# A change to a kernel

A Trainium2 kernel in raw Bass for eight cores. Each change is traced through the code before it is run; then its result is given, and at the end why.

## The inputs

The reference program's inputs, by name, type and shape, before any split over the cores:

~~~text
x: float32 [32, 100, 256]
ctx_1024: float32 [32, 361, 256]
mask_BxS2_if1: int32 [32, 361]
g_xattn: float32 [2]
g_ffn: float32 [2]
L0_xattn_Wq: float32 [256, 256]
L0_xattn_bq: float32 [256]
L0_xattn_Wk: float32 [256, 256]
L0_xattn_bk: float32 [256]
L0_xattn_Wv: float32 [256, 256]
L0_xattn_bv: float32 [256]
L0_xattn_Wo: float32 [256, 256]
L0_xattn_bo: float32 [256]
L0_ffn_w_gate: float32 [768, 256]
L0_ffn_w_up: float32 [768, 256]
L0_ffn_w_down: float32 [256, 768]
L1_xattn_wq: float32 [256, 256]
L1_xattn_wk: float32 [256, 256]
L1_xattn_wv: float32 [256, 256]
L1_xattn_wo: float32 [256, 256]
L1_xattn_rel_bias: float32 [32, 16]
L1_ffn_weight: float32 [256, 256]
~~~

## The kernel

This version passes the check below. Parts that the changes do not touch are left out, as marked.

~~~python
from contextlib import ExitStack, contextmanager
import concourse.bass as bass
from concourse import mybir
F32 = mybir.dt.float32
BF16 = mybir.dt.bfloat16
F32R = mybir.dt.float32r
I32 = mybir.dt.int32
I16 = mybir.dt.int16
U16 = mybir.dt.uint16
ALU = mybir.AluOpType
ACT = mybir.ActivationFunctionType
AX_X = mybir.AxisListType.X
RMAX = bass.bass_isa.ReduceOp.max
CORES = 8
B, T, D = 32, 100, 256
OWN = B // CORES
S = 361
H, DK = 16, 16
DV = DK + 1
C = D // 128
FF = 768
FC = FF // 128
BL = 32
G = 4
NG = B // G
GT = G * T
KC = 121
NKC = 3
# ... lines 29 to 34 left out
HALF = 8
LINE = NKC * KC + T - 1
@contextmanager
def semaphores(nc, prefix):
    taken = []
    def sem(name):
        taken.append(nc.alloc_semaphore(name=prefix + name))
        return taken[-1]
# ... lines 43 to 45 left out
def wait_from_one(eng, semaphore, value):
    if value > 0:
        eng.wait_ge(semaphore, value)
def split_product(nc, out, left, right, chunks):
    terms = [(c, a, b) for c in range(chunks) for a, b in ((0, 0), (0, 1), (1, 0))]
    for n, (c, a, b) in enumerate(terms):
        last = nc.tensor.matmul(out, left[a](c), right[b](c), start=(n == 0), stop=(n == len(terms) - 1))
    return last
# ... lines 54 to 57 left out
def load_stack(eng, tile, parts, order, t, loaded):
    row = 0
    for first, n in order:
        eng.dma_start(tile[row * DK:(row + n) * DK, :, :].rearrange("r h n -> r (h n)"),
                      parts[t, first:first + n, :, :].rearrange("p (d h) n -> (p d) (h n)", h=H)).then_inc(loaded, 16)
# ... lines 63 to 65 left out
def stage_setup0(nc, ap, dram, keep, x_first, c_first):
    with ExitStack() as ctx:
        sb = lambda n, s, d=F32: ctx.enter_context(nc.sbuf_tensor(n, s, d))
        sem = ctx.enter_context(semaphores(nc, "s_"))
        causal = sb("causal_f", [T + 1, 2, T])
# ... lines 71 to 77 stand in the diff
            (keep["ident"][:, :], ap["ident"]), (causal[:, :, :], ap["causal"]), (io[:, :], ap["ones_ident"]),
            (keep["mask"][:, :], ap["mask"]),
            (gate_in[:, 0:2], ap["g_xattn"].rearrange("(a n) -> a n", a=1).to_broadcast([128, 2])),
            (gate_in[:, 2:4], ap["g_ffn"].rearrange("(a n) -> a n", a=1).to_broadcast([128, 2])),
            (keep["select"][STACK:STACK + 2 * HALF, :], ap["select"]),
            (keep["bq"][:, :], ap["bq"]),
# ... lines 84 to 90 stand in the diff
        with nc.Block() as block:
            @block.sync
            def _(sp):
# ... lines 94 to 97 left out
            def _(pe):
# ... lines 99 to 101 left out
            def _(act):
                act.dma_start(onehot[:, :], ap["onehot"]).then_inc(line_loaded, 16)
                for dst, src in loads[1::2]:
                    act.dma_start(dst, src).then_inc(loaded, 16)
# ... lines 106 to 111 stand in the diff
                dve.wait_ge(loaded, 16 * len(loads))
# ... lines 113 to 121 stand in the diff
            @block.gpsimd
            def _(pool):
                nc.gpsimd.memset(keep["neg_half"][:, :], -0.5).then_inc(built, 1)
                nc.gpsimd.memset(keep["absmax"][:, :], 0.0).then_inc(built, 1)
# ... lines 126 to 135 left out
def weight_scales(dve, w4, n, ready):
    WMAX, STEPS = 7.0, 3
    name = w4["names"][n]
    scale, inv = w4["scale"][name][:, :], w4["inv"][name][:, :]
    blocks = w4["q"][name][:, :].rearrange("p (b i) -> p b i", i=BL)
    dve.tensor_reduce(scale, blocks, AX_X, ALU.max, apply_absolute_value=True).then_inc(ready, 1)
# ... lines 142 to 144 left out
    dve.reciprocal(inv, scale).then_inc(ready, 1)
def quantise_weights(pool, w4, k, scaled, chain):
# ... lines 147 to 155 left out
    if step == 0:
        done = pool.tensor_tensor(blocks, blocks, wide(w4["inv"]), ALU.mult)
    elif step == 1:
        done = pool.tensor_scalar(q, q, ROUND, ROUND, ALU.add, ALU.subtract)
    elif step == 2:
        done = pool.tensor_scalar(q, q, -WMAX - 1.0, WMAX, ALU.max, ALU.min)
# ... lines 162 to 170 stand in the diff
    w_names = w4["names"]
    w_blocks = {n: [(r, c) for c in range(C) for r in range(FC)] if n != "w_down" else
                [(c, r) for r in range(FC) for c in range(C)] for n in w_names}
    w_jobs = [(n, s, w_blocks[n][s:s + 4]) for n in w_names for s in range(0, C * FC, 4)]
    W_FIRST = PIECES * NG
    OWN_FIRST = W_FIRST + len(w_jobs)
# ... lines 177 to 179 left out
    BY_ACT = lambda j: W_FIRST <= j < OWN_FIRST or j < W_FIRST and j % PIECES in (X0, X1)
    TAIL = S - 2 * KC
    with ExitStack() as ctx:
        sb = lambda n, s, d=F32: ctx.enter_context(nc.sbuf_tensor("b_" + n, s, d))
        ps = lambda n, s: ctx.enter_context(nc.psum_tensor("b_" + n, s, F32))
        sem = ctx.enter_context(semaphores(nc, "b_"))
# ... lines 186 to 205 stand in the diff
        top = SC[:, 0, 4 * T:4 * T + HALF]
        ST = [ps(f"ST{n}", [128, 512]) for n in range(3)]
        PJ = ps("PJ", [128, 512])
        OP, M_ = ps("O", [128, 512]), ps("M", [128, 512])
        x_loaded = [sem(f"x_loaded{u}") for u in range(XSLOTS)]
        c_loaded, k_stored, q_stored, ks_loaded, qs_loaded = [[sem(f"{n}{u}") for u in range(2)] for n in (
            "c_loaded", "k_stored", "q_stored", "ks_loaded", "qs_loaded")]
        pad_loaded, stored = [[sem(f"{n}{u}") for u in range(SLOTS)] for n in ("pad_loaded", "stored")]
        (piece_mm, hi_ready, rest_ready, mid_ready, lo_ready, v_ready, turned, stats0, aggr0, var_eps0, rstd0_ready, xn0_ready,
         w_loaded, ones) = [sem(n) for n in (
             "piece_mm", "hi", "rest", "mid", "lo", "v", "turned", "stats0", "aggr0", "var_eps0", "rstd0", "xn0", "w_loaded",
             "ones")]
        (zeroed, pads_built, selected, s_mm, top_ready, high_ready, minus_ready, m_mm, m_ready, st_mm, p_ready, pv_mm,
         o_ready, oT_mm, rsum_ready, on_ready, onT_mm, onT_ready, y_mm, xb_ready, x1_ready, stats, aggr, var_eps,
         rstd_ready, xn_ready, xnT_mm, xnT_ready, absmax) = [sem(n) for n in (
             "zeroed", "pads_built", "selected", "s_mm", "top", "high", "minus", "m_mm", "m", "st_mm", "p", "pv_mm",
             "o", "oT_mm", "rsum", "on", "onT_mm", "onT", "y_mm", "xb", "x1", "stats", "aggr", "var_eps",
             "rstd", "xn", "xnT_mm", "xnT", "absmax")]
# ... lines 224 to 229 stand in the diff
        def w_done(t):
            return sum(3 if n % G > 1 else 1 for n in range(W_START, t))
        def bank(j):
            return ([PJ] + ST)[j % 4] if j < AHEAD else PJ
        def wait_emptied(eng, j):
# ... lines 235 to 241 stand in the diff
                if i in (OK0, OK1):
                    eng.wait_ge(rest_ready, 4 * NG + 2 * n + i - OK0 + 1)
                else:
                    eng.wait_ge(v_ready, 2 * NG + 2 * n + i - OV0 + 1)
            elif i in (V0, V1):
                eng.wait_ge(v_ready, 2 * g + i - V0 + 1)
            else:
                eng.wait_ge(rest_ready, 4 * g + {K0: 1, K1: 2, Q0: 3, Q1: 4}[i])
# ... lines 250 to 261 left out
        with nc.Block() as block:
            @block.sync
            def _(sp):
# ... lines 265 to 368 left out
                for u in range(SLOTS):
                    sp.wait_ge(stored[u], 16 * sum((2 if t < OWN else 1) for t in range(u, B - G, SLOTS)))
# ... lines 371 to 374 left out
                    sp.wait_ge(v1_stored[u], 16 * 2 * OWN // 2)
                sp.wait_ge(line_stored, 16)
# ... lines 377 to 386 stand in the diff
                    wait_emptied(pe, j - 4 if 4 <= j < AHEAD else max((n for n in range(j) if bank(n) is out), default=-1))
                    if j >= OWN_FIRST:
                        n, i = divmod(j - OWN_FIRST, OWN_PIECES)
                        if i == OK0:
                            pe.wait_ge(w1_loaded, 2 * 16)
                            pe.wait_ge(c_loaded[n % 2], 16 * C * ((NG + n + 1) // 2))
                        own = own_view(c[n % 2])
                        if i in (OK0, OK1):
                            for h in range(C):
                                last = nc.tensor.matmul(out[:, 0:S], wk1[:, h, (i - OK0) * 128:(i - OK0 + 1) * 128],
                                                        own[:, h, :], start=(h == 0), stop=(h == C - 1))
                        else:
                            for a in range(2 if i == OV0 else 1):
                                first = (2 * (i - OV0) + a) * KC
                                rows = min(KC, S - first)
                                for h in range(C):
                                    last = nc.tensor.matmul(out[0:rows, a * D:(a + 1) * D], own[:, h, first:first + rows],
                                                            wv1[:, h, :], start=(h == 0), stop=(h == C - 1))
                    elif j >= W_FIRST:
                        n, s, blocks = w_jobs[j - W_FIRST]
                        pe.wait_ge(w_chain, W_STEPS // len(w_names) * (w_names.index(n) + 1))
                        width = D if n != "w_down" else FF
                        for a, (r, cc) in enumerate(blocks):
                            last = transpose(nc, out[:, a * 128:(a + 1) * 128],
# ... lines 411 to 424 stand in the diff
                            last = transpose(nc, out[:, b * T:(b + 1) * T], xn0[:, b, (i - X0) * 128:(i - X0 + 1) * 128],
# ... lines 426 to 432 stand in the diff
                                     start=True, stop=False, skip_group_check=True)
                    for j in range(4):
                        last = nc.tensor.matmul(out[0:T, j * T:(j + 1) * T], left(heads + j), right(heads + j),
                                                start=False, stop=True, skip_group_check=True)
                    return last
                def batch(t):
                    return (t // G) % 2, slice(t % G * T, (t % G + 1) * T)
                def scores(t, h):
# ... lines 441 to 444 left out
                    if h == 0:
                        pe.wait_ge(pad_loaded[t % SLOTS], 2 * 16 * (t // SLOTS + 1))
                    wait_from_one(pe, top_ready, 2 * t + h)
                    for a in range(2):
                        last = masked(SC[:, a, :], keep["ones_ident"][:, :], pad_rhs[t % SLOTS], HALF * h + 4 * a,
# ... lines 450 to 458 left out
                def shifted(t, r):
# ... lines 460 to 463 left out
                    masked(ST[n % len(ST)], pad_lhs[t % SLOTS][:, :], keep["causal_rhs"], QUARTER * r,
                           lambda head: ks[u][:, head, cols], lambda head: qs[u][:, head, cols]).then_inc(st_mm, 1)
                def weighted_v(t, h):
                    pe.wait_ge(p_ready, 4 * t + 2 * h + 2)
                    if h == 0:
                        wait_from_one(pe, o_ready, t)
                        pe.wait_ge(v_ready, 2 * (t // G) + t % G // 2 + 1)
# ... lines 471 to 477 stand in the diff
                def turn_o(t):
                    pe.wait_ge(o_ready, t + 1)
                    wait_from_one(pe, x1_ready, t)
                    for g in range(4):
                        last = transpose(nc, M_[0:T, g * 128:(g + 1) * 128], o_sb[:, g * T:(g + 1) * T],
                                         keep["ident"][:, :])
                    last.then_inc(oT_mm, 1)
                def turn_rows(src, ready, t, first, done):
                    pe.wait_ge(ready, t + 1)
                    for cc in range(C):
                        last = transpose(nc, M_[:, first + cc * T:first + (cc + 1) * T], src[:, cc * 128:(cc + 1) * 128],
# ... lines 489 to 500 stand in the diff
                for j in range(AHEAD - 4, AHEAD):
                    wait_emptied(pe, j)
# ... lines 503 to 506 left out
                for t in range(B + 2):
                    main, ahead, tail, behind = t < B, t < B - 1, 0 < t <= B, t > 1
# ... lines 509 to 541 left out
            def _(act):
                def high(j, parts, m, bias, done_by):
# ... lines 544 to 551 left out
                def normalise(g):
                    act.wait_ge(rstd0_ready, g + 1)
                    wait_from_one(act, piece_mm, PIECES * (g - 1) + X1 + 1)
                    for b in range(G):
                        nc.scalar.activation(xn0[:, b, :], x[g % XSLOTS][:, b, :], ACT.Identity, bias=off0[:, b:b + 1],
                                             scale=rstd0[:, b:b + 1]).then_inc(xn0_ready, 1)
                def piece(j):
# ... lines 559 to 565 left out
                    if j >= OWN_FIRST:
                        n, i = divmod(j - OWN_FIRST, OWN_PIECES)
                        if i in (OK0, OK1):
                            act.wait_ge(piece_mm, j + 1)
# ... lines 570 to 573 left out
                            nc.scalar.copy(kp[n % 2][:, 0, i - OK0, 0:S], bank(j)[:, 0:S]).then_inc(hi_ready, 1)
                        elif i == OV0:
                            act.wait_ge(rest_ready, 4 * NG + 2 * n + 2)
                            nc.scalar.copy(kp[n % 2][:, 1, :, 0:S], krest[:, :, 0:S]).then_inc(mid_ready, 1)
                    elif j >= W_FIRST:
                        n, s, blocks = w_jobs[j - W_FIRST]
                        act.wait_ge(piece_mm, j + 1)
                        nc.scalar.copy(ffw[n][:, s * 128:(s + 4) * 128], bank(j)[:, :]).then_inc(turned, 1)
                    elif i in (K0, K1):
# ... lines 583 to 589 stand in the diff
                    act.wait_ge(m_mm, 2 * t + h + 1)
                    for b in range(2):
                        nc.scalar.copy(qs[t // G % 2][STACK:ROWS, HALF * h + 4 * b:HALF * h + 4 * b + 4,
                                                      t % G * T:(t % G + 1) * T],
                                       ST[(4 * t + 2 * h) % len(ST)][STACK:ROWS, 4 * T:5 * T]
                                       .rearrange("p (a n) -> p a n", a=1).to_broadcast([2 * HALF, 4, T])).then_inc(m_ready, 1)
                def exps(t, r):
                    n = 4 * t + r
                    act.wait_ge(st_mm, n + 1)
                    wait_from_one(act, pv_mm, 2 * (t - 1) + r // 2 + 1)
                    nc.scalar.activation(p[r][:, :, :].rearrange("p j n -> p (j n)"), ST[n % len(ST)][0:T, 0:4 * T],
                                         ACT.Exp).then_inc(p_ready, 1)
                def select(u, heads):
# ... lines 603 to 608 stand in the diff
                    piece(j)
                place_minus(0, 0)
                for t in range(B + 2):
                    main, ahead, tail, behind = t < B, t < B - 1, 0 < t <= B, t > 1
# ... lines 613 to 617 left out
                    if tail:
                        act.wait_ge(pv_mm, 2 * t)
                        nc.scalar.copy(o_sb[:, :], OP[:, 0:4 * T]).then_inc(o_ready, 1)
                    between(t, 1, piece)
                    if behind:
                        act.wait_ge(rstd_ready, t - 1)
                        wait_from_one(act, xnT_mm, t - 2)
                        nc.scalar.activation(xn[:, :], x1[(t - 2) % SLOTS][:, :], ACT.Identity, bias=off[:, 0:1],
                                             scale=rstd[:, 0:1]).then_inc(xn_ready, 1)
                    if ahead:
                        place_minus(t + 1, 0)
                    if main:
# ... lines 630 to 645 stand in the diff
                        nc.scalar.copy(w_gate[0][:, :], ffw["w_gate"][:, :]).then_inc(w_high, 1)
                    if t < 4:
                        heads = slice(4 * t, 4 * t + 4)
# ... lines 649 to 656 stand in the diff
                dve.memset(OP[:, :], 0.0).then_inc(zeroed, 1)
                def below(j, parts, m, bias, rest, n):
                    g = j // PIECES
                    dve.wait_ge(hi_ready, 4 * g + 2 * n + m + 1)
                    wait_from_one(dve, lo_ready, 2 * (g - 1) + n + 1)
                    dve.scalar_tensor_tensor(out=rest[:, m, :], in0=bank(j)[:, 0:GT], scalar=keep[bias][:, m:m + 1],
                                             in1=parts[g % 2][:, 0, m, :], op0=ALU.add, op1=ALU.subtract)\
                        .then_inc(rest_ready, 1)
                def normalise(g, i):
                    rows = x[g % XSLOTS]
                    if i < 2:
                        wait_from_one(dve, x_loaded[g % XSLOTS], 16 * ((g + XSLOTS - 1) // XSLOTS))
                        for b in range(2 * i, 2 * i + 2):
                            dve.bn_stats(st0[:, b, :], rows[:, b, :]).then_inc(stats0, 1)
# ... lines 671 to 678 left out
                def piece(j):
                    if j >= OWN_FIRST:
                        n, i = divmod(j - OWN_FIRST, OWN_PIECES)
                        if i in (OK0, OK1):
                            dve.wait_ge(hi_ready, 4 * NG + 2 * n + i - OK0 + 1)
                            dve.wait_ge(lo_ready, 2 * NG + n)
                            dve.tensor_tensor(krest[:, i - OK0, 0:S], bank(j)[:, 0:S], kp[n % 2][:, 0, i - OK0, 0:S],
                                              ALU.subtract).then_inc(rest_ready, 1)
                        else:
                            dve.wait_ge(pv_mm, 2 * G * (NG - 2))
                            dve.wait_ge(piece_mm, j + 1)
                            wait_from_one(dve, v1_stored[n % 2], 16 * 2 * (n // 2))
                            rows, a = (KC, slice(0, 2)) if i == OV0 else (TAIL, slice(2, 3))
                            dve.tensor_copy(va[n % 2][0:rows, a, :, 0:DK], bank(j)[0:rows, 0:(a.stop - a.start) * D]
                                            .rearrange("p (a h d) -> p a h d", h=H, d=DK)).then_inc(v_ready, 1)
                    g, i = divmod(j, PIECES)
                    if g >= NG:
                        return
                    if i in (K0, K1):
                        below(j, kp, i - K0, "bk", krest, 0)
# ... lines 699 to 713 stand in the diff
                        normalise(g + 1, i)
                def whole(j):
                    piece(j)
                    next_rows(j)
                def greatest(t, h):
# ... lines 719 to 726 left out
                    dve.tensor_scalar(minus[:, 0:HALF], top, -1.0, None, ALU.mult).then_inc(high_ready, 1)
                    dve.wait_ge(high_ready, n + 1)
                    dve.scalar_tensor_tensor(out=minus[:, HALF:2 * HALF], in0=top, scalar=-1.0,
                                             in1=minus[:, 0:HALF], op0=ALU.mult, op1=ALU.subtract).then_inc(minus_ready, 1)
# ... lines 731 to 736 left out
                oT = M_[0:T, :].rearrange("p (h d) -> p h d", d=32)
                for t in range(B + 2):
                    main, ahead, tail, behind = t < B, t < B - 1, 0 < t <= B, t > 1
                    if behind:
                        v = (t - 2) % SLOTS
                        dve.wait_ge(y_mm, t - 1)
                        dve.wait_ge(xb_ready, t - 1)
                        if t - 2 - SLOTS < OWN:
                            wait_from_one(dve, stored[v], 16 * 2 * (t - 2 - v) // SLOTS)
                        dve.scalar_tensor_tensor(out=x1[v][:, :], in0=M_[0:T, 0:D], scalar=keep["gates"][0:T, 0:1],
                                                 in1=xb[v][:, :], op0=ALU.mult, op1=ALU.add).then_inc(x1_ready, 1)
                        dve.wait_ge(x1_ready, t - 1)
                        wait_from_one(dve, xn_ready, t - 2)
                        dve.bn_stats(st[:, :], x1[v][:, :]).then_inc(stats, 1)
# ... lines 751 to 756 left out
                    several = 2 * t >= W_FIRST - AHEAD
# ... lines 758 to 760 left out
                    if tail:
                        dve.wait_ge(oT_mm, t)
                        dve.reciprocal(rsum[:, :], oT[:, :, DK]).then_inc(rsum_ready, 1)
# ... lines 764 to 773 left out
                    if behind:
                        dve.wait_ge(xn_ready, t - 1)
# ... lines 776 to 781 stand in the diff
                        weight_scales(dve, w4, W_SCALES.index(t), w_scaled)
                    if t == B - 1:
                        dve.wait_ge(w_high, 1)
                        dve.tensor_tensor(w_gate[1][:, :], ffw["w_gate"][:, :], w_gate[0][:, :], ALU.subtract)\
                            .then_inc(w_low, 1)
            @block.gpsimd
            def _(pool):
# ... lines 789 to 808 left out
                def piece(j):
                    g, i = divmod(j, PIECES)
                    if j >= OWN_FIRST and (j - OWN_FIRST) % OWN_PIECES == OV1:
                        n = (j - OWN_FIRST) // OWN_PIECES
                        pool.wait_ge(mid_ready, 2 * NG + n + 1)
                        pool.tensor_tensor(kp[n % 2][:, 2, :, 0:S], krest[:, :, 0:S], kp[n % 2][:, 1, :, 0:S], ALU.subtract)\
                            .then_inc(lo_ready, 1)
                    if i == K1 and 0 < g <= NG:
                        lowest(g - 1, qp, qrest, 1)
                    if i == K0 and 0 < g < NG:
# ... lines 819 to 824 stand in the diff
                    if t > 1:
                        pool.wait_ge(var_eps, t - 1)
                        wait_from_one(pool, xn_ready, t - 2)
                        pool.tensor_tensor(rstd[:, :], ve[:, :], keep["neg_half"][0:T, 0:1], ALU.pow).then_inc(pow1, 1)
                        pool.wait_ge(pow1, t - 1)
                        pool.tensor_scalar(off[:, :], mv[:, 0:1], rstd[:, 0:1], -1.0, ALU.mult, ALU.mult)\
                            .then_inc(rstd_ready, 1)
                    if t < B:
                        wait_from_one(pool, x_loaded[t // G % XSLOTS], 16 * ((t // G + XSLOTS - 1) // XSLOTS))
                        wait_from_one(pool, x1_ready, t - SLOTS + 1)
                        pool.tensor_tensor(xb[t % SLOTS][:, :], x[t // G % XSLOTS][:, t % G, :], keep["bo"][:, :], ALU.add)\
                            .then_inc(xb_ready, 1)
                    for half in range(2):
                        between(t, 2 * half, piece)
                        between(t, 2 * half + 1, piece)
                        if half == 0:
                            for k in range(min(W_STEPS, w_done(t)), min(W_STEPS, w_done(t + 1))):
                                quantise_weights(pool, w4, k, w_scaled, w_chain)
def stage_ffn(nc, ap, dram, keep, ffw, w_gate, xnT, up, gate, o_own, sc):
    with ExitStack() as ctx:
        sb = lambda n, s, d=F32: ctx.enter_context(nc.sbuf_tensor("c_" + n, s, d))
        sem = ctx.enter_context(semaphores(nc, "c_"))
# ... lines 847 to 849 left out
        xq = [[sb(f"x{part}{u}", [128, C, GT], F32R) for part in ("high", "low")] for u in range(2)]
        w_up = [sb(f"w_up_{part}", [128, FC * D], F32R) for part in ("high", "low")]
# ... lines 852 to 872 left out
        M = 2 * FC
        FIRST = FC * NG
        BY_DVE, BY_POOL, BY_ACT = range(3)
        turn = lambda k: k % 3
        size_by_act = lambda k: k % 3 == 0
        with nc.Block() as block:
            @block.sync
            def _(sp):
# ... lines 881 to 884 left out
            def _(pool):
# ... lines 886 to 912 left out
            def _(pe):
# ... lines 914 to 925 left out
            def _(act):
                def high(t):
# ... lines 928 to 970 left out
            def _(dve):
# ... lines 972 to 976 left out
                dve.tensor_reduce(sc["part"][:, 0:1], keep["absmax"][:, :], AX_X, ALU.max).then_inc(part_max, 1)
                dve.wait_ge(all_max, 1)
                dve.tensor_scalar(sc["scale"][:, 0:1], sc["max"][:, 0:1], 1.0 / QMAX, 1e-12, ALU.mult, ALU.max)\
# ... lines 980 to 982 left out
                def integers(t):
                    rows = x(group(0, t))
# ... lines 985 to 993 left out
                def low(t):
# ... lines 995 to 1036 left out
                dve.tensor_reduce(sc["part"][:, 1:2], sc["stat"][:, 0, :], AX_X, ALU.max).then_inc(part_max, 1)
                dve.wait_ge(all_max, 2)
                then(dve.tensor_scalar(sc["scale"][:, 1:2], sc["max"][:, 1:2], 1.0 / QMAX, 1e-12, ALU.mult, ALU.max))
# ... lines 1040 to 1053 left out
                then(dve.tensor_reduce(sc["part"][:, 2:3], sc["stat"][:, 1, :], AX_X, ALU.max))
                dve.tensor_reduce(sc["part"][:, 3:4], sc["stat2"][:, 0:CH], AX_X, ALU.max).then_inc(part_max, 1)
                dve.wait_ge(all_max, 3)
                then(dve.tensor_scalar(sc["scale"][:, 2:3], sc["max"][:, 2:3], 1.0 / QMAX, 1e-12, ALU.mult, ALU.max))
                then(dve.tensor_scalar(sc["scale"][:, 3:4], sc["max"][:, 3:4], sc["unit"][:, 0:1], None, ALU.mult))
                then(dve.tensor_scalar(sc["scale"][:, 3:4], sc["scale"][:, 3:4], 1.0 / QMAX, 1e-12, ALU.mult, ALU.max))
# ... lines 1060 to 1073 left out
                dve.tensor_reduce(sc["part"][:, 4:5], sc["stat2"][:, 0:CH], AX_X, ALU.max).then_inc(part_max, 1)
                dve.wait_ge(all_max, 4)
                then(dve.tensor_scalar(sc["scale"][:, 4:5], sc["max"][:, 4:5], sc["unit"][:, 1:2], None, ALU.mult))
                then(dve.tensor_scalar(sc["scale"][:, 4:5], sc["scale"][:, 4:5], 1.0 / QMAX, 1e-12, ALU.mult, ALU.max))
# ... lines 1078 to 1080 left out
def stage_own(nc, ap, out, dram, keep, ffw, w_down, o_own, sc, stored):
    NP = HALF // 2
    ROWS = STACK + 2 * HALF
    SLOTS = 4
    with ExitStack() as ctx:
        sb = lambda n, s, d=F32: ctx.enter_context(nc.sbuf_tensor("h_" + n, s, d))
        ps = lambda n, s: ctx.enter_context(nc.psum_tensor("h_" + n, s, F32))
        sem = ctx.enter_context(semaphores(nc, "h_"))
        slots = lambda n, s, d=F32: [sb(f"{n}{u}", s, d) for u in range(SLOTS)]
        qs, ks = slots("qs", [ROWS, H, T], BF16), slots("ks", [ROWS, H, S], BF16)
        va, x2, x4, x3 = slots("va", [KC, NKC, H, DV]), slots("x2", [T, D]), slots("x4", [T, D]), sb("x3", [T, D])
        place = lambda n, k: ffw[n][:, k * C * D:(k + 1) * C * D].rearrange("p (c n) -> p c n", c=C)
        wq, wf, below = [place("w_gate", k) for k in range(3)]
        w1 = {"wo1": place("w_up", 0), "sign": sb("sign", [128, C, D])}
        x1 = ffw["w_up"][0:T, C * D:(C + OWN) * D].rearrange("p (t n) -> p t n", t=OWN)
        bias, biasT = sb("bias", [T, H, S]), sb("biasT", [KC, H, NKC, T])
        ON_PE = (3, 7)
        two = lambda n, s: [sb(f"{n}_{part}", s, F32R) for part in ("high", "low")]
# ... lines 1099 to 1102 left out
        o_sb, rsum, on, onT = sb("o_sb", [128, 4 * T]), sb("rsum", [T, H]), sb("on", [T, D]), sb("onT", [128, C, T])
        st, mv, ve, rstd = sb("st", [T, 1, 6]), sb("mv", [T, 1, 2]), sb("ve", [T, 1]), sb("rstd", [T, 1])
        xn, xnT = sb("xn", [T, D]), sb("xnT", [128, C, T])
# ... lines 1106 to 1109 left out
        rows = sb("rows", [T, D])
        st0, mv0, ve0, rstd0 = sb("st0", [T, 1, 6]), sb("mv0", [T, 1, 2]), sb("ve0", [T, 1]), sb("rstd0", [T, 1])
        q32, qp = sb("q32", [128, C, T]), slots("qp", [128, PARTS, C, T], BF16)
        SC = [ps(f"S{u}", [T, 512]) for u in range(2)]
        ST = [ps(f"ST{u}", [128, 2, 512]) for u in range(2)]
        OP, M_ = ps("O", [128, 512]), ps("M", [128, 512])
        Y, XT = [ST[0][0:T, u, 0:D] for u in range(2)], [ST[1][:, u, 0:C * T].rearrange("p (c n) -> p c n", c=C) for u in range(2)]
# ... lines 1117 to 1136 left out
        QUARTER = H // 4
# ... lines 1138 to 1143 left out
        with nc.Block() as block:
# ... lines 1145 to 1333 left out
            def _(act):
# ... lines 1335 to 1409 left out
            def _(dve):
# ... lines 1411 to 1542 left out
            def _(pool):
# ... lines 1544 to 1561 left out
def program(nc, ap, out):
    dram = {n: nc.dram_tensor("scratch_" + n, s, d).ap() for n, s, d in (
# ... lines 1564 to 1571 left out
    with ExitStack() as ctx:
        sb = lambda n, s, d=F32: ctx.enter_context(nc.sbuf_tensor(n, s, d))
        keep = {"ident": sb("ident", [128, 128]), "ones_ident": sb("ones_ident", [T + 1, T], BF16),
                "select": sb("select", [STACK + 2 * HALF, H]),
                "neg_half": sb("neg_half", [128, 4]), "gates": sb("gates", [128, 4]), "absmax": sb("absmax", [128, B])}
        with ExitStack() as ffn:
            sbf = lambda n, s, d=F32: ffn.enter_context(nc.sbuf_tensor(n, s, d))
            sc = {"stat": sbf("stat", [128, 2, NG]), "stat2": sbf("stat2", [128, FC // 2 * NG]), "unit": sbf("unit", [128, 3]),
                  "part": sbf("part", [128, 5]), "max": sbf("max", [128, 5]), "scale": sbf("scale", [128, 5]),
                  "inv": sbf("inv", [128, 5])}
            ffw = {n: sbf("t_" + n, [128, FC * D]) for n in ("w_down", "w_gate", "w_up")}
            w_gate = [sbf(f"w_gate_{part}", [128, FC * D], F32R) for part in ("high", "low")]
            xnT = [sbf(f"xnT{u}", [128, C, T]) for u in range(G)]
            with ExitStack() as first:
                sb0 = lambda n, s, d=F32: first.enter_context(nc.sbuf_tensor(n, s, d))
                keep0 = {"mask": sb0("mask_i", [B, T], I32), "causal_rows": sb0("causal_rows", [T, T], BF16),
                         "causal_rhs": sb0("causal_rhs", [T + 1, 4, T], BF16),
# ... lines 1589 to 1595 stand in the diff
                      "scale": {n: sb0("scale_" + n, [128, FC * D // BL]) for n in names},
# ... lines 1597 to 1603 stand in the diff
            stage_own(nc, ap, out, dram, keep, ffw, w_gate, o_own, sc, out_stored)
def host_arrays(i):
    import numpy as np
    rows = lambda w: np.ascontiguousarray(w)
    tiles = lambda w: rows(w.reshape(-1, 128, w.shape[1]).transpose(1, 0, 2).reshape(128, -1))
    a = {"x": i["x"][:, ::-1], "ctxT": rows(i["ctx_1024"].transpose(2, 0, 1)), "mask": rows(i["mask_BxS2_if1"][:, :T]),
# ... lines 1610 to 1649 left out
~~~

## The check

Each version is built for the chip and then run in the instruction-level simulator with its race detector on. The run must end, and the outputs must be finite and agree with the reference within bounds. A version can fail by a data race, a semaphore race, a deadlock, NaN or inf, wrong values, a read of memory that it has not written, or a refusal by the build. The simulator fills memory that was never written with NaN and refuses most reads of bytes that still belong to an earlier tile.

## Change 1, to the kernel above

~~~diff
--- before.py
+++ after.py
@@ -71,7 +71,9 @@
         io = sb("io_f", [T + 1, T])
         gate_in = sb("gate_in", [128, 4])
         rel, onehot = sb("rel_sb", [32, H]), sb("onehot_sb", [32, LINE])
+        raw = {w: sb("raw_" + w, [128, C, D]) for w in ("wk", "wv", "wq", "wo")}
         LP = ctx.enter_context(nc.psum_tensor("s_LP", [H, 512], F32))
+        high_ready = sem("high")
         loaded, built, gated, line_loaded, line_mm, line_ready = [sem(n) for n in (
             "loaded", "built", "gated", "line_loaded", "line_mm", "line")]
         loads = [
@@ -84,7 +86,7 @@
             (keep["bk"][:, :], ap["bk"]),
             (keep["bv"][:, :], ap["bv"].rearrange("(a n) -> a n", a=1).to_broadcast([T, D])),
             (keep["bo"][:, :], ap["bo"].rearrange("(a n) -> a n", a=1).to_broadcast([T, D])),
-        ] + [(keep[w][:, :, :], ap[w].rearrange("(c p) n -> p c n", p=128)) for w in ("wk", "wv", "wq", "wo")]
+        ] + [(raw[w][:, :, :], ap[w].rearrange("(c p) n -> p c n", p=128)) for w in raw]
         first = [(c_first[:, h, :, :], ap["ctxT"][h * 128:(h + 1) * 128, 0:G, 0:T]) for h in range(C)] + [
             (x_first[:, :, :], ap["x"][0:G, :, :].rearrange("b q d -> q b d"))]
         loads = loads[:5] + first + loads[5:]
@@ -106,6 +108,9 @@
                 act.wait_ge(line_mm, 1)
                 nc.scalar.copy(keep["line"][:, :], LP[:, 0:LINE]).then_inc(line_ready, 1)
                 act.wait_ge(loaded, 16 * len(loads))
+                for w in raw:
+                    nc.scalar.activation(keep[w][0][:, :, :], raw[w][:, :, :], ACT.Copy,
+                                         scale=DK ** -0.5 if w == "wq" else 1.0).then_inc(high_ready, 1)
                 nc.scalar.activation(keep["gates"][:, :], gate_in[:, :], ACT.Tanh).then_inc(gated, 1)
             @block.vector
             def _(dve):
@@ -113,9 +118,12 @@
                 dve.tensor_copy(keep["causal_rows"][:, :], causal[0:T, 0, :]).then_inc(built, 1)
                 dve.tensor_copy(keep["causal_rhs"][:, :, :], causal[:, 1:2, :].to_broadcast([T + 1, 4, T])).then_inc(built, 1)
                 dve.tensor_copy(keep["ones_ident"][:, :], io[:, :]).then_inc(built, 1)
-                for name in ("wq", "bq"):
-                    at = (slice(None),) * len(keep[name].shape)
-                    dve.tensor_scalar(keep[name][at], keep[name][at], DK ** -0.5, None, ALU.mult).then_inc(built, 1)
+                dve.tensor_scalar(keep["bq"][:, :], keep["bq"][:, :], DK ** -0.5, None, ALU.mult).then_inc(built, 1)
+                for n, w in enumerate(raw):
+                    dve.wait_ge(high_ready, n + 1)
+                    dve.scalar_tensor_tensor(out=keep[w][1][:, :, :], in0=raw[w][:, :, :],
+                                             scalar=DK ** -0.5 if w == "wq" else 1.0, in1=keep[w][0][:, :, :],
+                                             op0=ALU.mult, op1=ALU.subtract).then_inc(built, 1)
                 dve.wait_ge(gated, 1)
                 dve.tensor_scalar(keep["bo"][:, :], keep["bo"][:, :], keep["gates"][0:T, 0:1], None, ALU.mult)\
                     .then_inc(built, 1)
@@ -162,9 +170,9 @@
     else:
         done = pool.tensor_tensor(blocks, blocks, wide(w4["scale"]), ALU.mult)
     done.then_inc(chain, 1)
-def stage_attn0(nc, ap, dram, keep, w4, ffw, w_gate, xnT, x_first, c_first):
+def stage_attn0(nc, ap, dram, keep, w4, ffw, w_gate, xnT, x_first, c_first, c_parts):
     ROWS = STACK + 2 * HALF
-    SLOTS, XSLOTS, QUARTER = 4, 4, HALF // 2
+    SLOTS, XSLOTS, VSLOTS, QUARTER = 4, 3, 4, HALF // 2
     K0, K1, V0, V1, X0, X1, Q0, Q1 = range(8)
     PIECES = 8
     AHEAD = 16
@@ -186,20 +194,22 @@
         ring = lambda n, k, s, d=F32: [sb(f"{n}{u}", s, d) for u in range(k)]
         x = [x_first] + [sb(f"x{u}", [T, G, D]) for u in range(1, XSLOTS)]
         c = [c_first, sb("c1", [128, C, G, T])]
-        xn0, xnT0 = sb("rows", [T, G, D]), sb("rowsT", [128, C, GT])
+        xn0 = sb("rows", [T, G, D])
+        xT = [sb(f"rowsT_{part}", [128, C, GT], F32R) for part in ("high", "low")]
         st0, mv0, ve0, rstd0 = sb("st0", [T, G, 6]), sb("mv0", [T, G, 2]), sb("ve0", [T, G]), sb("rstd0", [T, G])
         off0, off = sb("off0", [T, G]), sb("off", [T, 1])
         wk1, wv1 = sb("wk1", [128, C, D]), sb("wv1", [128, C, D])
         krest, qrest = sb("krest", [128, C, GT]), sb("qrest", [128, C, GT])
         kp, qp = ring("kp", 2, [128, PARTS, C, GT], BF16), ring("qp", 2, [128, PARTS, C, GT], BF16)
-        va = ring("va", XSLOTS, [KC, G, H, DV])
+        va = ring("va", VSLOTS, [KC, G, H, DV])
         qs, ks = ring("qs", 2, [ROWS, H, GT], BF16), ring("ks", 2, [ROWS, H, GT], BF16)
         xb, x1 = ring("xb", SLOTS, [T, D]), ring("x1", SLOTS, [T, D])
         pad_lhs, pad_rhs = ring("pad_lhs", SLOTS, [T + 1, T], BF16), ring("pad_rhs", SLOTS, [T + 1, 4, T], BF16)
         padded, pads = sb("padded", [B, T]), sb("pads", [B, T], BF16)
         minus = sb("minus", [T, 2 * HALF], BF16)
         p = ring("p", 4, [T, QUARTER, T])
-        o_sb, rsum, on, onT = sb("o_sb", [128, 4 * T]), sb("rsum", [T, H]), sb("on", [T, D]), sb("onT", [128, C, T])
+        o_sb, rsum, on = sb("o_sb", [128, 4 * T]), sb("rsum", [T, H]), sb("on", [T, D])
+        onT = [sb(f"onT_{part}", [128, C, T], F32R) for part in ("high", "low")]
         st, mv, ve, rstd = sb("st", [T, 6]), sb("mv", [T, 2]), sb("ve", [T, 1]), sb("rstd", [T, 1])
         xn = sb("xn", [T, D])
         SC = ps("S", [T, 2, 512])
@@ -224,6 +234,7 @@
         mask_eq, mask_neg, mask_stored = sem("mask_eq"), sem("mask_neg"), sem("mask_stored")
         w1_loaded, w_high, w_low = sem("w1_loaded"), sem("w_high"), sem("w_low")
         k1_stored, v1_stored = [[sem(f"{n}{u}") for u in range(2)] for n in ("k1_stored", "v1_stored")]
+        c_high, c_low, x_low, onT_low = sem("c_high"), sem("c_low"), sem("x_low"), sem("onT_low")
         pow0, times0, pow1 = sem("pow0"), sem("times0"), sem("pow1")
         line_stored, w_scaled, w_chain = sem("line_stored"), sem("w_scaled"), sem("w_chain")
         W_SCALES, W_START, W_STEPS = (0, 6, 10), 1, 4 * 4 * len(w_names)
@@ -235,7 +246,9 @@
             if j < 0:
                 return
             g, i = divmod(j, PIECES)
-            if BY_ACT(j):
+            if j < W_FIRST and i in (X0, X1):
+                eng.wait_ge(x_low, 2 * g + i - X0 + 1)
+            elif BY_ACT(j):
                 eng.wait_ge(turned, sum(BY_ACT(n) for n in range(j + 1)))
             elif j >= OWN_FIRST:
                 n, i = divmod(j - OWN_FIRST, OWN_PIECES)
@@ -377,10 +390,8 @@
             @block.tensor
             def _(pe):
                 def project(out, w, m, rhs):
-                    for h in range(C):
-                        last = nc.tensor.matmul(out, keep[w][:, h, m * 128:(m + 1) * 128], rhs(h),
-                                                start=(h == 0), stop=(h == C - 1))
-                    return last
+                    return split_product(nc, out, [lambda h, a=a: keep[w][a][:, h, m * 128:(m + 1) * 128] for a in range(2)],
+                                         [lambda h, a=a: rhs[a][:, h, :] for a in range(2)], C)
                 def piece(j):
                     g, i = divmod(j, PIECES)
                     out = bank(j)
@@ -411,14 +422,14 @@
                                              w4["q"][n][:, r * width + cc * 128:r * width + (cc + 1) * 128],
                                              keep["ident"][:, :])
                     elif i in (K0, K1):
-                        wait_from_one(pe, c_loaded[g % 2], 16 * C * ((g + 1) // 2))
-                        last = project(out[:, 0:GT], "wk", i - K0,
-                                       lambda h: c[g % 2][:, h, :, :].rearrange("p b n -> p (b n)"))
+                        pe.wait_ge(c_low, g + 1)
+                        last = project(out[:, 0:GT], "wk", i - K0, c_parts)
                     elif i in (V0, V1):
                         for b in range(2):
-                            for h in range(C):
-                                last = nc.tensor.matmul(out[0:T, b * D:(b + 1) * D], c[g % 2][:, h, 2 * (i - V0) + b, :],
-                                                        keep["wv"][:, h, :], start=(h == 0), stop=(h == C - 1))
+                            at = slice((2 * (i - V0) + b) * T, (2 * (i - V0) + b + 1) * T)
+                            last = split_product(nc, out[0:T, b * D:(b + 1) * D],
+                                                 [lambda h, a=a: c_parts[a][:, h, at] for a in range(2)],
+                                                 [lambda h, a=a: keep["wv"][a][:, h, :] for a in range(2)], C)
                     elif i in (X0, X1):
                         pe.wait_ge(xn0_ready, G * (g + 1))
                         for b in range(G):
@@ -426,7 +437,7 @@
                                              keep["ident"][0:T, 0:T])
                     else:
                         wait_emptied(pe, PIECES * g + X1)
-                        last = project(out[:, 0:GT], "wq", i - Q0, lambda h: xnT0[:, h, :])
+                        last = project(out[:, 0:GT], "wq", i - Q0, xT)
                     last.then_inc(piece_mm, 1)
                 def masked(out, lhs, rhs, heads, left, right):
                     nc.tensor.matmul(out[0:T, 0:4 * T], lhs, rhs[:, :, :].rearrange("p a n -> p (a n)"),
@@ -471,7 +482,7 @@
                     for j in range(HALF):
                         head = HALF * h + j
                         g, r = head // 4, 32 * (head % 4)
-                        last = nc.tensor.matmul(OP[r:r + DV, g * T:(g + 1) * T], va[t // G % XSLOTS][0:T, t % G, head, :],
+                        last = nc.tensor.matmul(OP[r:r + DV, g * T:(g + 1) * T], va[t // G % VSLOTS][0:T, t % G, head, :],
                                                 p[2 * h + j // QUARTER][:, j % QUARTER, :],
                                                 start=True, stop=True, tile_position=(0, r), skip_group_check=True)
                     last.then_inc(pv_mm, 1)
@@ -489,12 +500,10 @@
                                          keep["ident"][0:T, 0:T])
                     last.then_inc(done, 1)
                 def out_product(t):
-                    pe.wait_ge(onT_ready, t + 1)
+                    pe.wait_ge(onT_low, t + 1)
                     wait_from_one(pe, xnT_ready, t)
-                    for cc in range(C):
-                        last = nc.tensor.matmul(M_[0:T, 0:D], onT[:, cc, :], keep["wo"][:, cc, :],
-                                                start=(cc == 0), stop=(cc == C - 1))
-                    last.then_inc(y_mm, 1)
+                    split_product(nc, M_[0:T, 0:D], [lambda cc, a=a: onT[a][:, cc, :] for a in range(2)],
+                                  [lambda cc, a=a: keep["wo"][a][:, cc, :] for a in range(2)], C).then_inc(y_mm, 1)
                 for j in range(AHEAD):
                     piece(j)
                 scores(0, 0)
@@ -583,7 +592,7 @@
                         high(j, kp, i - K0, "bk", k_stored)
                     elif i in (X0, X1):
                         act.wait_ge(piece_mm, j + 1)
-                        nc.scalar.copy(xnT0[:, i - X0, :], bank(j)[:, 0:GT]).then_inc(turned, 1)
+                        nc.scalar.copy(xT[0][:, i - X0, :], bank(j)[:, 0:GT]).then_inc(turned, 1)
                     elif i in (Q0, Q1):
                         high(j, qp, i - Q0, "bq", q_stored)
                 def place_minus(t, h):
@@ -603,6 +612,7 @@
                     nc.scalar.copy(ks[u][STACK:ROWS, heads, :], keep["select"][STACK:ROWS, heads]
                                    .rearrange("p (h n) -> p h n", n=1).to_broadcast([2 * HALF, heads.stop - heads.start, GT]))\
                         .then_inc(selected, 1)
+                nc.scalar.copy(c_parts[0], c_first[:, :, :, :].rearrange("p c b n -> p c (b n)")).then_inc(c_high, 1)
                 select(0, slice(0, H))
                 normalise(0)
                 for j in range(AHEAD):
@@ -630,16 +640,16 @@
                         exps(t, 2)
                         exps(t, 3)
                     between(t, 2, piece)
-                    if tail:
-                        act.wait_ge(onT_mm, t)
-                        nc.scalar.copy(onT[:, :, :], M_[:, 0:C * T].rearrange("p (c n) -> p c n", c=C))\
-                            .then_inc(onT_ready, 1)
                     if behind:
                         v = (t - 2) % SLOTS
                         act.wait_ge(xnT_mm, t - 1)
                         wait_from_one(act, stored[v], 16 * sum((2 if n < OWN else 1) for n in range(v, t - 2, SLOTS)))
                         nc.scalar.copy(xnT[v][:, :, :], M_[:, C * T:2 * C * T].rearrange("p (c n) -> p c n", c=C))\
                             .then_inc(xnT_ready, 1)
+                    if tail:
+                        act.wait_ge(onT_mm, t)
+                        nc.scalar.copy(onT[0][:, :, :], M_[:, 0:C * T].rearrange("p (c n) -> p c n", c=C))\
+                            .then_inc(onT_ready, 1)
                     between(t, 3, piece)
                     if t == B - 2:
                         act.wait_ge(turned, sum(BY_ACT(n) for n in range(NPIECES)))
@@ -649,8 +659,13 @@
                         select(1, heads)
             @block.vector
             def _(dve):
+                def c_below(g):
+                    dve.wait_ge(c_high, g + 1)
+                    dve.tensor_tensor(c_parts[1], c[g % 2][:, :, :, :].rearrange("p c b n -> p c (b n)"), c_parts[0],
+                                      ALU.subtract).then_inc(c_low, 1)
                 dve.tensor_scalar(padded[:, :], keep["mask"][:, :], 0.0, None, ALU.is_equal).then_inc(mask_eq, 1)
-                for u in range(XSLOTS):
+                c_below(0)
+                for u in range(VSLOTS):
                     dve.memset(va[u][:, :, :, DK:DV], 1.0).then_inc(ones, 1)
                 dve.wait_ge(mask_eq, 1)
                 dve.tensor_scalar(pads[:, :], padded[:, :], NEG, None, ALU.mult).then_inc(mask_neg, 1)
@@ -699,15 +714,21 @@
                     elif i in (V0, V1):
                         b = 2 * (i - V0)
                         if g == 0:
-                            dve.wait_ge(ones, XSLOTS)
+                            dve.wait_ge(ones, VSLOTS)
                         dve.wait_ge(piece_mm, j + 1)
-                        wait_from_one(dve, pv_mm, 2 * G * (g - XSLOTS + 1))
-                        dve.tensor_tensor(va[g % XSLOTS][0:T, b:b + 2, :, 0:DK],
+                        wait_from_one(dve, pv_mm, 2 * G * (g - VSLOTS + 1))
+                        dve.tensor_tensor(va[g % VSLOTS][0:T, b:b + 2, :, 0:DK],
                                           bank(j)[0:T, :].rearrange("p (b h d) -> p b h d", b=2, h=H),
                                           keep["bv"][:, :].rearrange("p (b h d) -> p b h d", b=1, h=H)
                                           .to_broadcast([T, 2, H, DK]), ALU.add).then_inc(v_ready, 1)
+                    elif i in (X0, X1):
+                        dve.wait_ge(turned, sum(BY_ACT(n) for n in range(j + 1)))
+                        dve.tensor_tensor(xT[1][:, i - X0, :], bank(j)[:, 0:GT], xT[0][:, i - X0, :], ALU.subtract)\
+                            .then_inc(x_low, 1)
                     elif i in (Q0, Q1):
                         below(j, qp, i - Q0, "bq", qrest, 1)
+                        if i == Q1 and g + 1 < NG:
+                            c_below(g + 1)
                 def next_rows(j):
                     g, i = divmod(j - Q0, PIECES)
                     if i < 3 and 0 <= g < NG - 1:
@@ -776,6 +797,10 @@
                         dve.tensor_reduce(keep["absmax"][0:T, t - 2:t - 1], xn[:, :], AX_X, ALU.max,
                                           apply_absolute_value=True).then_inc(absmax, 1)
                     between(t, 2, whole)
+                    if tail:
+                        dve.wait_ge(onT_ready, t)
+                        dve.tensor_tensor(onT[1][:, :, :], M_[:, 0:C * T].rearrange("p (c n) -> p c n", c=C), onT[0][:, :, :],
+                                          ALU.subtract).then_inc(onT_low, 1)
                     between(t, 3, whole)
                     if t in W_SCALES:
                         dve.wait_ge(w_loaded, 16 * len(w_names))
@@ -819,6 +844,11 @@
                         turn_variance(g)
                     if i == V1 and g < NG:
                         lowest(g, kp, krest, 0)
+                    if i == X1 and g + 1 < NG:
+                        pool.wait_ge(c_loaded[(g + 1) % 2], 16 * C * ((g + 2) // 2))
+                        pool.wait_ge(piece_mm, PIECES * g + V1 + 1)
+                        pool.tensor_copy(c_parts[0], c[(g + 1) % 2][:, :, :, :].rearrange("p c b n -> p c (b n)"))\
+                            .then_inc(c_high, 1)
                 for j in range(AHEAD):
                     piece(j)
                 for t in range(B + 2):
@@ -1589,7 +1619,9 @@
                          "line": sb0("line", [H, LINE]),
                          "bq": sb0("bq_sb", [128, C]), "bk": sb0("bk_sb", [128, C]),
                          "bv": sb0("bv_sb", [T, D]), "bo": sb0("bo_sb", [T, D])}
-                keep0.update((w, sb0(w + "_sb", [128, C, D])) for w in ("wq", "wk", "wv", "wo"))
+                keep0.update((w, [sb0(f"{w}_{part}", [128, C, D], F32R) for part in ("high", "low")]) for w in ("wv", "wq", "wo"))
+                spare = lambda a, n, m: [t[:, a:a + n * m].rearrange("p (c n) -> p c n", c=n) for t in w_gate]
+                keep0["wk"], c_parts = spare(C * GT, C, D), spare(0, C, GT)
                 keep0.update(keep)
                 names = ("w_gate", "w_up", "w_down")
                 w4 = {"names": names, "q": {n: sb0("q_" + n, [128, FC * D]) for n in names},
@@ -1597,7 +1629,7 @@
                       "inv": {n: sb0("inv_" + n, [128, FC * D // BL]) for n in names}}
                 x_first, c_first = sb0("x_first", [T, G, D]), sb0("c_first", [128, C, G, T])
                 stage_setup0(nc, ap, dram, keep0, x_first, c_first)
-                stage_attn0(nc, ap, dram, keep0, w4, ffw, w_gate, xnT, x_first, c_first)
+                stage_attn0(nc, ap, dram, keep0, w4, ffw, w_gate, xnT, x_first, c_first, c_parts)
             o_own = sbf("o_own", [128, FC, GT])
             with nc.sbuf_tensor("up", [128, FC, B * T], F32) as up, nc.sbuf_tensor("gate", [128, FC, B * T], F32) as gate:
                 stage_ffn(nc, ap, dram, keep, ffw, w_gate, xnT, up, gate, o_own, sc)
~~~

### Trace

1. Hunks, in order.
- Setup: `raw` holds the four fp32 weights. ACT writes `keep[w][0]`, DVE writes `keep[w][1]`, with the new semaphore `high_ready`.
- attn0: `XSLOTS` goes 4→3, with `VSLOTS` 4 for `va`. `xT` and `onT` become F32R pairs. New semaphores are `c_high`, `c_low`, `x_low` and `onT_low`.
- `wait_emptied`: X pieces now wait on `x_low`.
- PE: K, V, Q and output products become `split_product`.
- ACT: it copies `c_parts[0]` for group 0, and the xnT copy moves before the onT copy.
- DVE: it gains `c_below`, low halves of X, and the low half of onT.
- Pool: it copies `c_parts[0]` for later groups.
- Program: `wk` and `c_parts` live inside `w_gate`.

2. Spare space. Each `w_gate` tile has FC*D = 1536 columns. `c_parts` takes 0:800 (C*GT = 2*400), and `wk` takes 800:1312. They are disjoint and inside the tile. Net growth elsewhere is three weight pairs minus the old four (+4096 B), `xT` (+3200), `onT` (+800), minus one x slot (4096). That is +4000 B per partition; the total cannot be formed from the printed lines.

3. Setup. Does each half have its source before it is read? ACT waits `16 * len(loads)`, copies wk, wv, wq, wo and increments `high_ready` to 1..4. DVE waits n+1 in the same dictionary order and computes `raw*scale - high`. The scale for wq is DK^-0.5 in both halves. `bq` is still scaled once by DVE. The Tanh and `gated` follow on ACT and wait for nothing from DVE, so no cycle arises. The number of loads is unchanged.

4. `c_parts`, first trips. ACT's first new instruction reads `c_first` and brings `c_high` to 1. DVE waits 1, reads `c_first` and `c_parts[0]`, writes `c_parts[1]`, and brings `c_low` to 1. PE waits `c_low >= 1` at K0 of group 0. Pool at j=5 waits `c_loaded[1] >= 32` and `piece_mm >= 4`, then overwrites `c_parts[0]`. Piece 3 is V1, the last PE reader. DVE at j=7 runs `c_below(1)` with `c_high >= 2`. PE at j=8 waits `c_low >= 2`.
Could Pool's increment satisfy DVE's first wait? Pool sits behind `piece_mm >= 4`, which sits behind `c_low >= 1`, which follows that wait. The two incrementers are therefore ordered.

5. Middle and last trips. For g=2, Pool at j=21 waits `c_loaded[1] >= 16*2*2 = 64`, the same value the removed PE wait gave for group 3: (3+1)//2 = 2. It also waits `piece_mm >= 20`. DVE then acts at j=23, and PE at j=24. The last copy is for group 7 at j=53. The raw `c` slot is read before `c_low`, hence before V1 of that group, so a refill guarded by V1 stays safe. The refill's own lines are left out.

6. Overwrite by the real gate weights. At t=30, ACT waits for every `turned` increment before writing `w_gate[0]`. Those include X1 of group 7 (j=61), whose `piece_mm` comes after V1 at j=59 on PE; the Trainium skill's tensor engine page says matmuls complete in program order. All reads of `wk` and `c_parts` precede it. DVE writes `w_gate[1]` only after `w_high`. The aliasing closes.

7. X pieces. ACT copies the bank into `xT[0]` and increments `turned`. DVE waits on the same count, reads the bank and writes `xT[1]`. The two bank readers are serial. PE's reuse waits `x_low >= 2g+i-X0+1`, and Q0 goes through `wait_emptied(PIECES*g+X1)`, so both halves exist. At g=0 these values are 1 and 2; at g=7 they are 15 and 16. ACT's overwrite for g+1 waits for an X piece issued after Q1 of g, which closes the reuse of both halves.

8. Split products in PSUM. A V piece writes two 256-column regions of one bank, each with its own `start`. The second start clears bits over the whole bank, per the Trainium skill's PSUM page, but the first group's six matmuls are finished and its data stay. K and Q use 400 columns and output uses 256, both within 512. Both operands of every term are F32R tiles, written by ACT, DVE or Pool from SBUF, or by ACT and DVE from PSUM. Pool touches no PSUM.

9. `M_`. DVE now reads onT columns after `onT_ready >= t`. ACT issues the xnT copy first and the onT copy second on a strict FIFO queue, so DVE's read does not meet ACT's xnT read of the same bank. PE's next product waits `onT_low >= t+1` and `xnT_ready >= t`. Could PE still be writing onT transposes while ACT copies xnT, which it now does first? If PE issues the onT transposes before the xn ones, `xnT_mm` covers both. If it issues them the other way, the new order opens an overlap. The calls are in the lines left out. The xn transposes overwrite columns 200:400 of the turned `oT` that DVE reads until `on_ready`, and `turn_rows` waits only for its own `ready`; placing the `on` call first fits that need. This is not proved.

10. DVE/PE/ACT cycle at the end of an iteration. DVE waits `onT_ready` after slot 2, and ACT produces it after its slot 2 and xnT. PE's output product already depended on ACT's slot 2. DVE's slot 3 follows its subtract, so no printed edge runs backwards. At t=33, `tail` is false on both engines.

11. `XSLOTS` 3. Waits for x are 16*((g+2)//3): 0 for g=0, 16 for g=1..3, 32 for g=4, which agrees with slots 0,1,2,0,1. `va` keeps four slots, and its waits use `VSLOTS`. If two pieces run per iteration, `normalise(3,0)` on DVE comes at j=22, t=3. It needs group 3 in slot 0, hence Pool's xb for t=3. Pool reaches that xb near the top of t=3, needing `var_eps >= 2`, `xn_ready >= 1` and `x1_ready >= 0`, none of it later than DVE's own t=3 head. The margin shrinks to almost nothing, yet computing engines form no cycle. Whether the sync queue reaches the load in time depends on lines left out.

12. Weighing. The printed dataflow closes: counts, aliases and bank readers agree on first, middle and last trips. The riskiest new access is `c_parts[0]`, rewritten by Pool while PE may read it; `pool.wait_ge(piece_mm, PIECES * g + V1 + 1)` closes it. Residual risks are a hang through the tighter x ring, then a bank overlap in `M_`, both in unseen lines. The forecast is a pass with moderate confidence.

Verdict before the run: it passes the check (chance of passing: 64 in 100).

### Result

The version failed with a data race.

~~~text
PsumBankConflict: PSUM bank conflict (core 0): Activation READ(b_M) and the earlier PE WRITE(b_M) both use PSUM bank 7, partitions 0-31, and nothing orders them: the earlier instruction is PE instruction #360 and engine Activation is only synchronized with PE instructions through #358.
Prior Instruction I-965 :  PE Matmult out=[dt.float32@b_M_set+100:[[512, 128], [1, 100]]] in=[dt.float32@ident_set:[[128, 100], [1, 100]], dt.float32@b_on_set+128:[[256, 100], [1, 128]]] start_tensor_calc=True stop_tensor_calc=True is_transpose=True tile_size=(128, 128) tile_position=(0, 0)  update:S[b_onT_mm]++1
Current Instruction I-4455 : ACT TensorCopy wait:S[b_xnT_mm]>=1 out=[dt.float32@xnT0_set:[[200, 128], [1, 200]]] in=[dt.float32@b_M_set+200:[[512, 128], [1, 200]]]  update:S[b_xnT]++1
~~~

## Trying a fix

Step 9 named this overlap as unproved. ACT's xnT copy of `b_M` columns 200:400 waits only `xnT_mm` >= 1, PE through #358; #360, into columns 100:200, increments `onT_mm` later. The moved copy lost that wait. Restoring it first keeps DVE's subtract behind both ACT reads.

~~~diff
--- before.py
+++ after.py
@@ -644,4 +644,5 @@
                         v = (t - 2) % SLOTS
                         act.wait_ge(xnT_mm, t - 1)
+                        act.wait_ge(onT_mm, min(t, B))
                         wait_from_one(act, stored[v], 16 * sum((2 if n < OWN else 1) for n in range(v, t - 2, SLOTS)))
                         nc.scalar.copy(xnT[v][:, :, :], M_[:, C * T:2 * C * T].rearrange("p (c n) -> p c n", c=C))\
~~~

Before the change ACT also waited `onT_mm` >= t ahead of the xnT copy, so the wait brings no new cycle; at t = B + 1 it asks for B, which is already due. PE's next product still waits for `xnT_ready` and `onT_low`. No space is added. The remaining risk is a second fault in left-out lines, such as the shorter x ring or the refill of `c`. Chance of passing: 82 in 100.

The patched version deadlocked.

~~~text
DeadlockException: Deadlock detected!
simulate(): machine quiescent with 11 timeline(s) still parked — deadlock:
  Core 0: DVE waits for SP, SP waits for DVE.
  Core 0: DVE is stuck at I-5740 (BNStats, kernel.py:686): b_x_loaded0 (Sem104) is 0 and must be >= 16. SP I-228 (DMACopy, kernel.py:281) would add 16, but comes 2 instructions after I-224, where SP is stuck; 1 more instruction would add to it.
  Core 0: SP is stuck at I-224 (DMACopy, kernel.py:349): b_x1 (Sem159) is 2 and must be >= 3. DVE I-5756 (TensorScalarPtr, kernel.py:768) would add 1, but comes 10 instructions after I-5740, where DVE is stuck; 29 more instructions would add to it.
  Core 0: ACT is stuck at I-4498 (TensorCopy, kernel.py:601): b_m_mm (Sem146) is 9 and must be >= 10. PE I-1098 (Matmult, kernel.py:467) would add 1, but comes 8 instructions after I-1089, where PE is stuck; 54 more instructions would add to it.
[cut]
~~~

### A second try, on top of the first

The first fault is gone; one that it hid now shows. DVE stands at the BNStats of group 3: with `XSLOTS` 3 it uses slot 0, held by group 0 until Pool's xb at t=3. `next_rows` calls `normalise(3, 0)` at j=22. `b_x1` is 2, so DVE is in t=3. SP must first see 3, which DVE adds at t=4; its load comes two instructions later. The cut 4→3 closes that cycle; step 11's judgement fell short. This repair is to restore four slots at no space. Slot 1 would hold groups 1 and 5, last read by Pool at t=23. `ffw["w_down"]` is first written at j=70, after PE waits `w_chain` >= 48, which Pool completes at t=24: `w_done(24)` is 47 and `w_done(25)` is 48. Slot 3, with group 7, could not lie there.

~~~diff
--- before.py
+++ after.py
@@ -173,5 +173,5 @@
 def stage_attn0(nc, ap, dram, keep, w4, ffw, w_gate, xnT, x_first, c_first, c_parts):
     ROWS = STACK + 2 * HALF
-    SLOTS, XSLOTS, VSLOTS, QUARTER = 4, 3, 4, HALF // 2
+    SLOTS, XSLOTS, VSLOTS, QUARTER = 4, 4, 4, HALF // 2
     K0, K1, V0, V1, X0, X1, Q0, Q1 = range(8)
     PIECES = 8
@@ -193,5 +193,6 @@
         sem = ctx.enter_context(semaphores(nc, "b_"))
         ring = lambda n, k, s, d=F32: [sb(f"{n}{u}", s, d) for u in range(k)]
-        x = [x_first] + [sb(f"x{u}", [T, G, D]) for u in range(1, XSLOTS)]
+        x = [x_first, ffw["w_down"][0:T, 0:G * D].rearrange("p (g d) -> p g d", g=G)] + [
+            sb(f"x{u}", [T, G, D]) for u in range(2, XSLOTS)]
         c = [c_first, sb("c1", [128, C, G, T])]
         xn0 = sb("rows", [T, G, D])
~~~

Group 3 gets a slot of its own again, so its load no longer stands behind `b_x1` >= 3, and the ring runs as in the passing kernel. The view takes 1024 of 1536 columns and the space total is unchanged. Risks are an unseen early use of `ffw["w_down"]`, and Pool's earlier wait for `c_loaded`, whose refill is left out; the run got past the one for group 3. Chance of passing: 77 in 100.

The patched version passed the check.

The patched version passes, so the check accepts the restored `onT_mm` wait and a fourth x slot over `ffw["w_down"]`; it was not run on a chip. The patch cures both faults. It gives up the cut to three x slots, while `VSLOTS` and the split products stay, and it makes the slot's safety rest on the Pool order behind `w_chain`. As to "the run got past the one for group 3", the pass bears that wait out.

## Why change 1 failed

The Trainium skill's PSUM page states the first rule per bank and quadrant, so disjoint columns do not separate ACT's copy from PE's transposes. In the kernel before the change, `act.wait_ge(onT_mm, t)` stood ahead of both copies and covered PE's writes for either.

A chip would be harmed when the two accesses overlap: the page reports a collision error and mostly wrong data for a reader colliding with a TensorE write.

The second rule concerns a ring and a queue that runs in program order. A wait closes no such cycle when neither the awaited load nor any instruction ahead of it on its own queue depends on work behind that wait. Here the load of group 3 stood in SP's order behind a wait for DVE's x1 of the next iteration. With four slots, group 3 did not reuse group 0's slot, and the prefetch in `next_rows` at t=3 had its rows.

The trace in hindsight. Step 9 reached the right place and asked the right question: "If it issues them the other way, the new order opens an overlap." It then leaned on "placing the `on` call first fits that need", admitted that this was not proved, and step 12 ranked it a residual risk.

Printed code already pointed the other way. With `on` first, `turn_rows` for xn waits for `xn_ready` alone. PE could then write the bank while the old ACT order copied onT after `onT_mm`, and no printed line would order the two. The old copy order fits xn first, where one wait for `onT_mm` covers both writes.

Step 11 found the exact place of the second fault, `normalise(3,0)` at j=22, t=3, and its counts stand. That the computing engines form no cycle is true of those engines alone, and the step left the sync queue open. The cycle runs through SP: the rows are freed in the same iteration in which DVE wants the next ones, and the load that refills them stands on SP behind a wait for an x1 that DVE adds only in the next iteration. Step 12 named both faults as residual risks, yet forecast a pass and ranked `c_parts[0]` the riskiest access, and it was wrong that the bank readers agree. The step 9 argument that DVE's subtract does not meet ACT's xnT read holds, also in the patched version.

To carry over. When two PSUM copies on one engine are swapped, list which PE writes to the same bank and quadrants, at whatever columns, each leading wait covered, and infer the PE order by testing which order would have kept the passing version free of conflicts. When a ring loses a slot, follow the refill through the DMA queue as well, since a store ahead of it may wait for the next iteration of the consumer.
